# Main stage: spreading the chunk loads over the units and shortening the lead of the x split

A Trainium2 kernel in raw Bass, reviewed for correctness before it was run.

## The reference

~~~python
import numpy as np
import jax
import jax.numpy as jnp
def _softmax(x, axis=-1):
    return jax.nn.softmax(x, axis=axis)
def _gelu(x):
    return jax.nn.gelu(x, approximate=True)
def _silu(x):
    return jax.nn.silu(x)
def _sigmoid(x):
    return jax.nn.sigmoid(x)
def _layernorm(x, axis=-1, eps=1e-5):
    m = jnp.mean(x, axis=axis, keepdims=True)
    v = jnp.var(x, axis=axis, keepdims=True)
    return (x - m) / jnp.sqrt(v + eps)
def _scatter_add(tgt, idx, src, axis=0):
    return tgt.at[idx].add(src)
def _segment_sum(src, seg, n):
    return jax.ops.segment_sum(src, seg, n)
kernel_name = 'mk_conv_seq_d2_conv_nchw16_695aad'
def setup_inputs(seed: int = 0):
    np.random.seed(seed)
    _w = jnp.asarray
    def _rec_inputs():
        import jax
        import jax.numpy as jnp
        _gk = jax.random.key(seed)
        x = -7.109e-05 + 0.9999 * jax.random.normal(jax.random.fold_in(_gk, 1), (16, 16, 512, 512), jnp.float32)
        return x
    x = _rec_inputs()
    def _L0_conv_setup():
        import jax, jax.numpy as jnp
        import numpy as np
        def _conv2d_same(x, w, b):
            y = jax.lax.conv_general_dilated(x, w, window_strides=(1, 1), padding=((1, 1), (1, 1)), dimension_numbers=('NCHW', 'OIHW', 'NCHW'))
            return y + b[None, :, None, None]
        key = jax.random.key(seed)
        ks = jax.random.split(key, 5)
        B, C, H, W = (16, 16, 512, 512)
        K = 3
        bound = float(np.sqrt(1.0 / (C * K * K)))
        x = jax.random.normal(ks[0], (B, C, H, W), dtype=jnp.float32)
        w1 = jax.random.uniform(ks[1], (C, C, K, K), minval=-bound, maxval=bound, dtype=jnp.float32)
        b1 = jax.random.uniform(ks[2], (C,), minval=-bound, maxval=bound, dtype=jnp.float32)
        w2 = jax.random.uniform(ks[3], (C, C, K, K), minval=-bound, maxval=bound, dtype=jnp.float32)
        b2 = jax.random.uniform(ks[4], (C,), minval=-bound, maxval=bound, dtype=jnp.float32)
        return {'x': x, 'w1': w1, 'b1': b1, 'w2': w2, 'b2': b2}
    _L0_conv_all = _L0_conv_setup()
    _L0_conv_in = {k: v for k, v in _L0_conv_all.items() if k in ('w1', 'b1', 'w2', 'b2', )}
    del _L0_conv_all
    def _L1_conv_setup():
        import jax, jax.numpy as jnp
        import numpy as np
        WL = 8
        LOSS_TH = 10.0
        BIT = 8
        def _round(x):
            return jnp.round(x)
        def part_quant1(x, mx, bitwidth, en=1):
            if en == 1:
                lsb = 2.0 ** (_round(jnp.log2(mx / 2.0 ** (bitwidth - 1))) + 1.0)
            else:
                lsb = 2.0 ** (_round(jnp.log2(mx / 2.0 ** bitwidth)) + 1.0)
            return _round(x / lsb) * lsb
        key = jax.random.key(seed)
        x = jax.random.normal(key, (1, 16, 1024, 1024), dtype=jnp.float32)
        return {'x': x}
    _L1_conv_all = _L1_conv_setup()
    _L1_conv_in = {k: v for k, v in _L1_conv_all.items() if k in ()}
    del _L1_conv_all
    return {
        "x": x,
        "L0_conv_w1": _L0_conv_in["w1"],
        "L0_conv_b1": _L0_conv_in["b1"],
        "L0_conv_w2": _L0_conv_in["w2"],
        "L0_conv_b2": _L0_conv_in["b2"],
    }
def reference(x, L0_conv_w1, L0_conv_b1, L0_conv_w2, L0_conv_b2):
    import jax
    import jax.numpy as jnp
    def _L0_conv_ref(x, w1, b1, w2, b2):
        import jax, jax.numpy as jnp
        import numpy as np
        def _conv2d_same(x, w, b):
            y = jax.lax.conv_general_dilated(x, w, window_strides=(1, 1), padding=((1, 1), (1, 1)), dimension_numbers=('NCHW', 'OIHW', 'NCHW'))
            return y + b[None, :, None, None]
        out = _conv2d_same(x, w1, b1)
        out = jax.nn.relu(out)
        out = _conv2d_same(out, w2, b2)
        return out + x
    def _L1_conv_ref(x):
        import jax, jax.numpy as jnp
        import numpy as np
        WL = 8
        LOSS_TH = 10.0
        BIT = 8
        def _round(x):
            return jnp.round(x)
        def part_quant1(x, mx, bitwidth, en=1):
            if en == 1:
                lsb = 2.0 ** (_round(jnp.log2(mx / 2.0 ** (bitwidth - 1))) + 1.0)
            else:
                lsb = 2.0 ** (_round(jnp.log2(mx / 2.0 ** bitwidth)) + 1.0)
            return _round(x / lsb) * lsb
        B, N, H, W = x.shape
        wl = WL
        Wb, Hb = (W // wl, H // wl)
        x_left = jnp.pad(x[..., :W - 1], ((0, 0), (0, 0), (0, 0), (1, 0)))
        xc = x - x_left
        In_max = jnp.abs(xc).max()
        x1 = part_quant1(xc, In_max, BIT, en=1)
        b = x1.reshape(B, N, H, Wb, wl).transpose(0, 1, 3, 2, 4)
        c = b.reshape(B, N, Wb, Hb, wl, wl).transpose(0, 2, 3, 1, 4, 5)
        d = c.reshape(B, Wb, Hb, N, wl * wl).transpose(0, 1, 2, 4, 3)[0]
        d1 = jnp.swapaxes(d, -1, -2)
        a1 = d1[:, :, 0:1, :]
        a2 = d1[:, :, 1:2, :]
        a3 = jnp.ones_like(a1)
        a_base = jnp.concatenate([a1, a2, a3], axis=2)
        flat = ((a1.max(-1) - a1.min(-1)).squeeze(-1) < 1e-06) & ((a2.max(-1) - a2.min(-1)).squeeze(-1) < 1e-06)
        ATA = jnp.einsum('whik,whjk->whij', a_base, a_base)
        det = jnp.linalg.det(ATA)
        eye3 = jnp.eye(3, dtype=x.dtype)
        ATA = jnp.where((det == 0)[..., None, None], eye3, ATA)
        ATA_inv = jnp.linalg.inv(ATA)
        base = ATA_inv @ a_base
        p = base @ d
        r = jnp.swapaxes(a_base, -1, -2) @ p
        r1 = part_quant1(jnp.swapaxes(r, -1, -2), In_max, BIT, en=1)
        loss_sum = ((d1 - r1) ** 2).sum(-1)
        rr = jnp.where((loss_sum <= LOSS_TH)[..., None], r1, d1)
        rr = jnp.where(flat[:, :, None, None], d1, rr)
        rr = rr.reshape(Wb, Hb, N, wl, wl).transpose(2, 1, 3, 0, 4).reshape(N, H, W)[None]
        return rr + x_left
    def _gn(v, G=8, eps=1e-5):
        B_, C_, H_, W_ = v.shape
        g = v.reshape(B_, G, C_ // G, H_, W_)
        m = jnp.mean(g, axis=(2, 3, 4), keepdims=True)
        s = jnp.var(g, axis=(2, 3, 4), keepdims=True)
        return ((g - m) / jnp.sqrt(s + eps)).reshape(v.shape)
    def _ln_c(v, eps=1e-6):
        m = jnp.mean(v, axis=1, keepdims=True)
        s = jnp.var(v, axis=1, keepdims=True)
        return (v - m) / jnp.sqrt(s + eps)
    def _ln_t(v, eps=1e-5):
        m = jnp.mean(v, axis=-1, keepdims=True)
        s = jnp.var(v, axis=-1, keepdims=True)
        return (v - m) / jnp.sqrt(s + eps)
    def _to_tokens(v):
        B_, C_, H_, W_ = v.shape
        return v.reshape(B_, C_, H_ * W_).transpose(0, 2, 1)
    def _from_tokens(t, like):
        B_, C_, H_, W_ = like.shape
        return t.transpose(0, 2, 1).reshape(B_, C_, H_, W_)
    x = _L0_conv_ref(x, L0_conv_w1, L0_conv_b1, L0_conv_w2, L0_conv_b2)
    x = _L1_conv_ref(x)
    return x
_drawn_inputs = setup_inputs
def setup_inputs(seed=0):
    import zlib
    import numpy as np
    out = dict(_drawn_inputs(seed))
    spreads = {}
    factors = {}
    for name, (base, spread) in spreads.items():
        noise = np.random.default_rng([zlib.crc32(name.encode()), seed]).standard_normal(out[name].shape)
        drawn = base * np.exp(spread * noise) if base else spread * noise
        out[name] = jnp.asarray(drawn.astype(out[name].dtype))
    for name, factor in factors.items():
        out[name] = (out[name] * factor).astype(out[name].dtype)
    return out
~~~

## The kernel before

This version passed the check below.

Parts that the change does not touch are left out, as marked.

~~~python
from contextlib import ExitStack, nullcontext
import concourse.bass as bass
from concourse import mybir
F32 = mybir.dt.float32
F32R = mybir.dt.float32r
BF16 = mybir.dt.bfloat16
U8 = mybir.dt.uint8
I32 = mybir.dt.int32
ALU = mybir.AluOpType
ACT = mybir.ActivationFunctionType
AX = mybir.AxisListType
B, C, H, W = 16, 16, 512, 512
BR = 6
KR = BR + 2
OFF = -H % BR
BANDS = (H + OFF) // BR
PY = C * BR
RING = 6
RP = 3
AHEAD = 2
LEAD = 3
LX = 5
TURNS = (BANDS - 2) // RING - 1
LOADED = 3 * 16
STORED = 2 * 16
IMAGES = B - 1
STEP = 2
UNITS = STEP * IMAGES
XR, HR, CR, YR = 10, 5, 15, 5
P1R, P2R = 5, 3
STATS = 9
LEAD1, LEADH, LEADX = 3, 4, 7
CHUNK = 16
CHUNKS = H // CHUNK
CW = 128
NW = W // CW
WB = CW // 8
MAGIC = 1.5 * 2.0 ** 23
LOSS_TH = 10.0
class Band:
    def __init__(self, off, turn):
        self.n = turn * RING + off
        self.slot = off % RING
        self.ring_turn = turn + off // RING
        self.row = turn * (RING * BR) + (off * BR - OFF)
        self.off = off
        self.first, self.last = off == 0, off == BANDS - 1
def bands(eng):
    yield Band(0, 0)
    with eng.Fori(0, TURNS) as turn:
        for u in range(RING):
            yield Band(1 + u, turn)
    for off in range(1 + TURNS * RING, BANDS):
        yield Band(off, 0)
class Unit:
    def __init__(self, step, j, chunks):
        self.j, self.n = j, step * UNITS + j
        self.half, self.place = divmod(j, IMAGES)
        self.image = 1 + self.place
        self.band = step * STEP + self.half
        self.row = step * (STEP * BR) + (self.half * BR - OFF)
        static = isinstance(step, int)
        self.first, self.last = static and self.band == 0, static and self.band == BANDS - 1
        self.step = step
        self.chunks = chunks[self.half]
    def turn(self, ring, ahead=0):
        return self.step * (UNITS // ring) + (self.j + ahead) // ring
    def kind(self, ahead=0):
        if not isinstance(self.step, int):
            return 0
        return kind((self.n + ahead) // IMAGES)
def units(eng, chunk_work):
    def step(u, chunk, chunks):
        work = chunk_work(chunk) if chunk is not None else iter(())
        at = next(work, None)
        for j in range(UNITS):
            yield Unit(u, j, chunks)
            while at == j:
                at = next(work, None)
        assert at is None
    yield from step(0, 1, (1, 1))
    with eng.Fori(1, CHUNKS - 1) as u:
        yield from step(u, u + 1, (u, u + 1))
    with eng.Fori(CHUNKS - 1, BANDS // STEP - 1) as u:
        yield from step(u, None, (CHUNKS - 1, CHUNKS))
    yield from step(BANDS // STEP - 1, None, (CHUNKS, CHUNKS))
def is_zero(n):
    return isinstance(n, int) and n == 0
def kind(off):
    return {0: 1, BANDS - 1: 2}.get(off % BANDS, 0)
class Program:
    def __init__(self, nc, ctx):
        self.nc, self.ctx = nc, ctx
        self.stage_names = iter(range(9))
    def sem(self, name):
        return self.ctx.enter_context(self.nc.semaphore(name))
    def sb(self, name, shape, dt=F32, ctx=None):
        return (ctx or self.ctx).enter_context(self.nc.sbuf_tensor(name, shape, dt))
def only_if(eng, flag):
    return nullcontext() if flag is None else eng.If(eng.value_load(flag, min_val=0, max_val=1) != 0)
def build(nc, x, w1, b1, w2, b2, out):
    with ExitStack() as ctx:
        p = Program(nc, ctx)
        p.x, p.out = x, out
        p.y0_scr = nc.dram_tensor("y0_scratch", [C, H, W + 1], F32, kind="Internal").ap()
        p.rr_scr = nc.dram_tensor("rr_scratch", [C, H, W], F32, kind="Internal").ap()
        p.stat_scr = nc.dram_tensor("stat_scratch", [H // 8, NW, STATS, WB], F32, kind="Internal").ap()
        p.w1h, p.w1l, p.w2h, p.w2l = (p.sb(n, [128, 3, 128], F32R) for n in ("w1h", "w1l", "w2h", "w2l"))
        p.bias1 = p.sb("bias1", [128, 3])
        p.keep1 = p.sb("keep1", [128, 3])
        p.bias2 = p.sb("bias2", [128, 1])
        p.keep_y = p.sb("keep_y", [128, 1])
        p.amax0 = p.sb("amax0", [128, 1])
        p.amax1 = p.sb("amax1", [128, 1])
        p.amax = p.sb("amax", [128, 1])
        p.scales = p.sb("scales", [128, 4])
        p.flag = p.sb("flag", [1, 1], I32)
        weights_stage(p, w1, b1, w2, b2)
        image0_stage(p)
        bases_stage(p, p.amax0, None)
        main_stage(p, "a", None)
        verdict_stage(p)
        bases_stage(p, p.amax, p.flag[0:1, 0:1])
        main_stage(p, "b", p.flag[0:1, 0:1])
def weights_stage(p, w1, b1, w2, b2):
    nc = p.nc
    with ExitStack() as ctx:
        taps1 = p.sb("taps1", [128, 3, 128], F32, ctx)
        taps2 = p.sb("taps2", [128, 3, 128], F32, ctx)
        ones = p.sb("ones", [128, 1], F32, ctx)
        cleared = p.sem("taps_cleared")
        taps_in = p.sem("taps_in")
        masks = p.sem("masks")
        w_split = p.sem("w_split")
        block = ctx.enter_context(nc.Block())
        loads = 12 + 8 + 2 + 2
        def columns(r, first, last):
            lo, hi = max(r - 2, first), min(r + 1, last)
            return lo, hi, slice(2 - r + lo, 2 - r + hi)
        @block.sync
        def _(sp):
            sp.wait_ge(cleared, 1)
            for r in range(KR):
                rows = slice(r, PY, BR) if r < BR else slice(PY + r - BR, 128, 2)
                for first, last, shift in ((0, BR, 0), (BR - 2, BR, 2)):
                    lo, hi, taps = columns(r, first, last)
                    if lo < hi:
                        dst = taps1[rows, :, (lo + shift) * C:(hi + shift) * C]
                        sp.dma_start(dst, w1[:, :, taps, :].rearrange("i k y o -> i k (y o)")).then_inc(taps_in, 16)
        @block.scalar
        def _(act):
            act.wait_ge(cleared, 1)
            for r in range(KR):
                q = (r - 2) % KR * C
                lo, hi, taps = columns(r, 0, BR)
                act.dma_start(taps2[q:q + C, :, lo * C:hi * C],
                              w2[:, :, taps, :].rearrange("i k y o -> i k (y o)")).then_inc(taps_in, 16)
            act.dma_start(p.bias1[:, 0:1], b1.rearrange("(a c) -> a c", a=1).broadcast_to([KR, C])).then_inc(taps_in, 16)
            act.dma_start(p.bias2[0:PY, :], b2.rearrange("(c a) -> c a", a=1).broadcast_to([C, BR])).then_inc(taps_in, 16)
            act.wait_ge(masks, 1)
            for j in range(OFF, BR):
                act.dma_start(p.keep_y[j:PY:BR, :], ones[0:C, :]).then_inc(taps_in, 16)
        @block.gpsimd
        def _(pool):
            nc.gpsimd.memset(ones[:, :], 1.0).then_inc(masks, 1)
            nc.gpsimd.memset(p.keep1[:, :], 1.0).then_inc(masks, 1)
            pool.wait_ge(masks, 2)
            nc.gpsimd.affine_select(out=p.keep1[:, 1:2], in_=p.keep1[:, 1:2], compare_op=ALU.is_ge, fill=0.0,
                                    base=-(OFF - 1) * C, pattern=[[0, 1]], channel_multiplier=1).then_inc(masks, 1)
            nc.gpsimd.affine_select(out=p.keep1[:, 2:3], in_=p.keep1[:, 2:3], compare_op=ALU.is_ge, fill=0.0,
                                    base=(BR - 1) * C - 1, pattern=[[0, 1]], channel_multiplier=-1).then_inc(masks, 1)
        @block.vector
        def _(dve):
            nc.vector.memset(taps1[:, :, :], 0.0)
            nc.vector.memset(taps2[:, :, :], 0.0)
            nc.vector.memset(p.keep_y[:, :], 0.0)
            nc.vector.memset(p.bias2[:, :], 0.0).then_inc(cleared, 1)
            nc.vector.memset(p.w2h[:, :, :].bitcast(F32), 0.0).then_inc(w_split, 1)
            nc.vector.memset(p.w2l[:, :, :].bitcast(F32), 0.0).then_inc(w_split, 1)
            dve.wait_ge(taps_in, loads * 16)
            dve.wait_ge(masks, 4)
            dve.wait_ge(w_split, 2)
            for c in (1, 2):
                nc.vector.tensor_tensor(out=p.bias1[:, c:c + 1], in0=p.bias1[:, 0:1], in1=p.keep1[:, c:c + 1],
                                        op=ALU.mult)
            taps2_v = taps2[:, :, 0:PY].rearrange("p k (j o) -> p k o j", j=BR)
            w2h_v = p.w2h[:, :, 0:PY].rearrange("p k (o j) -> p k o j", j=BR)
            w2l_v = p.w2l[:, :, 0:PY].rearrange("p k (o j) -> p k o j", j=BR)
            for k in range(3):
                nc.vector.tensor_copy(w2h_v[:, k], taps2_v[:, k])
            nc.vector.tensor_copy(p.w1h[:, :, :], taps1[:, :, :]).then_inc(w_split, 1)
            dve.wait_ge(w_split, 3)
            for k in range(3):
                nc.vector.tensor_tensor(out=w2l_v[:, k], in0=taps2_v[:, k], in1=w2h_v[:, k].bitcast(F32),
                                        op=ALU.subtract)
            nc.vector.tensor_tensor(out=p.w1l[:, :, :], in0=taps1[:, :, :], in1=p.w1h[:, :, :].bitcast(F32),
                                    op=ALU.subtract).then_inc(w_split, 1)
def image0_stage(p):
    nc = p.nc
    stage = ExitStack()
    NBS = BANDS
    def sem(name):
        return p.sem(f"{name}_0")
    def sb(name, shape, dt=F32):
        return p.sb(f"{name}_0", shape, dt, stage)
    xt = sb("xt", [128, RING, W])
    xh = sb("xh", [128, RING, W + 2], F32R)
    xl = sb("xl", [128, RING, W + 2], F32R)
    ht = sb("ht", [128, RING, W])
    hh = sb("hh", [128, RING, W + 2], F32R)
    hl = sb("hl", [128, RING, W + 2], F32R)
    yt = sb("yt", [128, RING, W + 1])
    diff = sb("diff", [128, 2, W + 1])
    part = sb("part", [128, 2])
    P1 = stage.enter_context(nc.psum_tensor("P1_0", [128, RP, W], F32))
    P2 = stage.enter_context(nc.psum_tensor("P2_0", [128, RP, W], F32))
# ... lines 217 to 235 left out
    def _(sp):
        sp.wait_ge(edges, 1)
        for b in bands(sp):
# ... lines 239 to 244 left out
            else:
                if b.last:
                    sp.wait_ge(x_zeroed, 2)
                sp.dma_start(xt[0:PY, s, :], p.x[0, :, bass.ds(b.row, BR), :]).then_inc(x_in[s], 48 if b.last else 32)
            if not b.last:
                sp.dma_start(xt[PY:128, s, :], p.x[0, :, bass.ds(b.row + BR, 2), :]).then_inc(x_in[s], 16)
        for i in range(LX):
            sp.wait_ge(y_done, NBS + i + 1)
            sp.sem_inc(x_in[(NBS + i) % RING], LOADED)
    @block.gpsimd
    def _(pool):
# ... lines 256 to 306 left out
    def _(pe):
# ... lines 308 to 314 left out
        def conv1(n, s, fresh, count=1):
            pe.wait_ge(x_split, n + 1)
            if not fresh:
                pe.wait_ge(h_ready, n + (1 - RP))
            conv(P1, s, xh, xl, p.w1h, p.w1l, conv1_done, count)
# ... lines 320 to 407 left out
def bases_stage(p, amax, flag):
# ... lines 409 to 415 left out
    HW = W // 2
# ... lines 417 to 431 left out
    def blocks(t):
        return t.rearrange("p r (b c) -> p b r c", c=8)
    @block.sync
    def _(sp):
        with only_if(sp, flag):
            for i in range(2):
                for half in range(2):
                    sp.dma_start(yb[64 * half:64 * half + 64, i, :, :],
                                 p.y0_scr[i, :, half * HW:half * HW + HW + 1].rearrange("(b r) w -> b r w", r=8)
                                 ).then_inc(y_in, 16)
            sp.wait_ge(ready, 2)
            for half in range(2):
                sp.dma_start(p.stat_scr[:, 2 * half:2 * half + 2, :, :],
                             laid[64 * half:64 * half + 64, :, :, :]).then_inc(stored, 16)
            sp.wait_ge(stored, 32)
    @block.scalar
    def _(act):
        with only_if(act, flag):
            act.wait_ge(ready, 1)
            for i in range(2):
                act.wait_ge(diffs, i + 1)
                nc.scalar.activation(tb[:, i, :, :], tb[:, i, :, :], ACT.Copy, bias=MAGIC,
                                     scale=p.scales[:, 1:2]).then_inc(steps, 1)
                act.wait_ge(steps, 3 * i + 1)
                nc.scalar.activation(ab[:, i, :, :], tb[:, i, :, :], ACT.Copy, bias=-MAGIC).then_inc(steps, 1)
                act.wait_ge(steps, 3 * i + 2)
                nc.scalar.activation(tb[:, i, :, :], ab[:, i, :, :], ACT.Square).then_inc(steps, 1)
    @block.gpsimd
    def _(pool):
        with only_if(pool, flag):
            pool.wait_ge(steps, 5)
            nc.gpsimd.tensor_tensor(out=p12[:, :, :], in0=ab[:, 0, :, :], in1=ab[:, 1, :, :],
                                    op=ALU.mult).then_inc(product, 1)
    @block.vector
    def _(dve):
        link = Chain(dve, links)
        S1, S2, I11, I12, I22, ML, NM64, M, keep = (st[:, i, :] for i in range(STATS))
        S11, S12, S22, C11, C12, C22, U, V, HIGH, LOW, FLAT = (st[:, STATS + i, :] for i in range(11))
        lsb, inv, lsb2 = p.scales[:, 0:1], p.scales[:, 1:2], p.scales[:, 2:3]
        def tt(o, a, b, op):
            link(nc.vector.tensor_tensor(out=o, in0=a, in1=b, op=op))
        def scalar(o, a, c, d, op0, op1=None):
            if d is None:
                link(nc.vector.tensor_scalar(o, a, c, None, op0))
            else:
                link(nc.vector.tensor_scalar(o, a, c, d, op0, op1))
        def reduced(dst, t, op=ALU.add):
            link(nc.vector.tensor_reduce(dst, blocks(t), op=op, axis=AX.XY))
        with only_if(dve, flag):
            power_of_two(nc, link, cs, lsb, amax)
            link(nc.vector.reciprocal(cs[:, 2:3], lsb))
            scalar(cs[:, 3:4], cs[:, 2:3], 1.25, None, ALU.mult)
            scalar(inv.bitcast(I32), cs[:, 3:4].bitcast(I32), 0x7F800000, None, ALU.bitwise_and)
            nc.vector.tensor_tensor(out=lsb2, in0=lsb, in1=lsb, op=ALU.mult).then_inc(ready, 1)
            dve.wait_ge(ready, 1)
            dve.wait_ge(y_in, 64)
            for i in range(2):
                nc.vector.tensor_tensor(out=tb[:, i, :, :], in0=yb[:, i, :, 1:HW + 1], in1=yb[:, i, :, 0:HW],
                                        op=ALU.subtract).then_inc(diffs, 1)
            for i, s, ss, f in ((0, S1, S11, FLAT), (1, S2, S22, V)):
                dve.wait_ge(steps, 3 * i + 2)
                reduced(s, ab[:, i])
                reduced(HIGH, ab[:, i], ALU.max)
                reduced(LOW, ab[:, i], ALU.min)
                dve.wait_ge(steps, 3 * i + 3)
                reduced(ss, tb[:, i])
                tt(HIGH, HIGH, LOW, ALU.subtract)
                scalar(HIGH, HIGH, lsb, None, ALU.mult)
                scalar(f, HIGH, 1e-6, None, ALU.is_lt)
            tt(U, FLAT, V, ALU.mult)
            scalar(keep, U, -1.0, 1.0, ALU.mult, ALU.add)
            dve.wait_ge(product, 1)
            reduced(S12, p12)
            for dst, s, q, r in ((C11, S11, S1, S1), (C12, S12, S1, S2), (C22, S22, S2, S2)):
                tt(U, q, r, ALU.mult)
                link(nc.vector.scalar_tensor_tensor(out=dst, in0=U, scalar=-1.0 / 64, in1=s, op0=ALU.mult, op1=ALU.add))
            tt(U, C11, C22, ALU.mult)
            tt(V, C12, C12, ALU.mult)
            tt(U, U, V, ALU.subtract)
            scalar(M, U, 0.0, None, ALU.is_equal)
            tt(U, U, M, ALU.add)
            link(nc.vector.reciprocal(V, U))
            scalar(U, M, -1.0, 1.0, ALU.mult, ALU.add)
            tt(V, V, U, ALU.mult)
            scalar(NM64, U, 1.0 / 64, None, ALU.mult)
            tt(I11, V, C22, ALU.mult)
            tt(I22, V, C11, ALU.mult)
            link(nc.vector.scalar_tensor_tensor(out=I12, in0=V, scalar=-1.0, in1=C12, op0=ALU.mult, op1=ALU.mult))
            scalar(ML, M, lsb2, None, ALU.mult)
            for g in range(2):
                link(nc.vector.tensor_copy(laid[:, g, :, :], st[:, 0:STATS, g * WB:(g + 1) * WB]))
            nc.vector.memset(cs[:, 0:1], 0.0).then_inc(ready, 1)
    stage.close()
def main_stage(p, tag, flag):
    nc = p.nc
    stage = ExitStack()
    NU = BANDS * IMAGES
    def sem(name):
        return p.sem(f"{name}_{tag}")
    def sb(name, shape, dt=F32):
        return p.sb(f"{name}_{tag}", shape, dt, stage)
    xt = sb("xt", [128, XR, W])
    xh = sb("xh", [128, HR, W + 2], F32R)
    xl = sb("xl", [128, HR, W + 2], F32R)
    ht = sb("ht", [128, CR, W])
    hh = sb("hh", [128, HR, W + 2], F32R)
    hl = sb("hl", [128, HR, W + 2], F32R)
    yt = sb("yt", [128, YR, W + 1])
    ot = sb("ot", [128, YR, W])
    rt = sb("rt", [128, STEP, W])
    zero = sb("zero", [32, W])
    diff = sb("diff", [128, 2, W + 1])
    part = sb("part", [128, 2])
    P1 = stage.enter_context(nc.psum_tensor(f"P1_{tag}", [128, P1R, W], F32))
    P2 = stage.enter_context(nc.psum_tensor(f"P2_{tag}", [128, P2R, W], F32))
    C2 = 0
    BASE1, BASE2, ALL = range(3)
    yb = sb("yb", [128, 3, 8, CW + 1])
    tb = sb("tb", [128, 3, 8, CW])
    bs = sb("bs", [128, STATS, WB])
    a1 = sb("a1", [128, 8, CW], BF16)
    a2 = sb("a2", [128, 8, CW], BF16)
    dq = sb("dq", [128, 8, CW], BF16)
    pa = sb("pa", [128, 8, CW])
    pb = sb("pb", [128, 8, CW])
    rr = sb("rr", [128, 8, CW])
    o0 = sb("o0", [128, 8, CW])
    st = sb("st", [128, 10, WB])
    msk = sb("msk", [128, WB], U8)
    edges = sem("edges")
    x_in = [sem(f"x_in{s}") for s in range(XR)]
    x_high = sem("x_high")
    x_split = sem("x_split")
    conv1_done = sem("conv1_done")
    h_ready = sem("h_ready")
    h_carried = sem("h_carried")
    h_high = sem("h_high")
    h_split = sem("h_split")
    conv2_done = sem("conv2_done")
    y_done = sem("y_done")
    y_diff = sem("y_diff")
    y_max = sem("y_max")
    first_max = sem("first_max")
    r_in = [sem(f"r_in{s}") for s in range(STEP)]
    added = sem("added")
    stored = [sem(f"stored{s}") for s in range(YR)]
    max_parts = sem("max_parts")
    max_done = sem("max_done")
    bs_in = sem("bs_in")
    b_in = [sem(f"b_in{i}") for i in range(3)]
    b_diff = sem("b_diff")
    b_scaled = sem("b_scaled")
    b_quant = sem("b_quant")
    b_prod2 = sem("b_prod2")
    b_coeff = sem("b_coeff")
    b_term2 = sem("b_term2")
    b_err = sem("b_err")
    b_err2 = sem("b_err2")
    b_proj = sem("b_proj")
    rr_raw = sem("rr_raw")
    rr_done = sem("rr_done")
    b_out = sem("b_out")
    rr_stored = sem("rr_stored")
    o0_stored = sem("o0_stored")
    links = sem("links")
    passed = sem("passed")
    passed_sp = sem("passed_sp")
    passed_act = sem("passed_act")
    def rows_of(t, k, w0, width):
        return t[:, bass.ds(k * CHUNK, CHUNK), w0:w0 + width].rearrange("c (b r) w -> c b r w", r=8)
    def blocks(t):
        return t[:, :, :].rearrange("p r (b c) -> p b r c", c=8)
    def pix(t):
        return t[:, :, :].rearrange("p r (b c) -> p r b c", c=8)
    def wide(c):
        return c.rearrange("p (a b c) -> p a b c", a=1, c=1).broadcast_to([128, 8, WB, 8])
    block = stage.enter_context(nc.Block())
    @block.sync
    def _(sp):
        def load_chunk(k):
            for i, unit in ((BASE1, 3), (BASE2, 6), (ALL, 12)):
                yield unit
                if not is_zero(k):
                    if i == BASE1:
                        sp.wait_ge(b_diff, k * 3)
                    elif i == ALL:
                        sp.wait_ge(b_out, k)
                    sp.sem_inc(passed_sp, 1)
                of = p.y0_scr if i == ALL else p.y0_scr[i:i + 1, :, :].broadcast_to([C, H, W + 1])
                for g in range(NW):
                    sp.dma_start(yb[32 * g:32 * g + 32, i, :, :], rows_of(of, k, g * CW, CW + 1)).then_inc(b_in[i], 16)
            yield 15
            for g in range(NW):
                stats = p.stat_scr[bass.ds(k * 2, 2), g, :, :].rearrange("b (a s) w -> a b s w", a=1)
                sp.dma_start(bs[32 * g:32 * g + 32, :, :], stats.broadcast_to([C, 2, STATS, WB])).then_inc(bs_in, 16)
        def load_result(b):
            s = b.half
            if b.first:
                sp.wait_ge(rr_stored, NW * 16)
                for r in range(OFF, BR):
                    sp.dma_start(rt[r:PY:BR, s, :], p.rr_scr[:, r - OFF, :]).then_inc(r_in[s], 16)
            else:
                if not is_zero(b.step):
                    sp.wait_ge(added, b.n - LEADX + (YR - IMAGES))
                    sp.sem_inc(passed_sp, 1)
                sp.wait_ge(rr_stored, b.chunks * (NW * 16))
                sp.sem_inc(passed_sp, 1)
                sp.dma_start(rt[0:PY, s, :], p.rr_scr[:, bass.ds(b.row, BR), :]).then_inc(r_in[s], STORED)
        with only_if(sp, flag):
            for _ in load_chunk(0):
                pass
            sp.wait_ge(edges, 2)
            for b in units(sp, load_chunk):
                s = b.j % XR
                sp.wait_ge(y_done, b.n + 1)
                sp.sem_inc(passed_sp, 1)
                if b.first:
                    for r in range(OFF, BR):
                        sp.dma_start(xt[r:PY:BR, s, :], p.x[b.image, :, r - OFF, :]).then_inc(x_in[s], 16)
                else:
                    sp.dma_start(xt[0:PY, s, :], p.x[b.image, :, bass.ds(b.row, BR), :]).then_inc(x_in[s], 32)
                rest = zero[:, :] if b.last else p.x[b.image, :, bass.ds(b.row + BR, 2), :]
                sp.dma_start(xt[PY:128, s, :], rest).then_inc(x_in[s], 16)
                if b.place == LEADX:
                    load_result(b)
            for i in range(LEADX):
                sp.wait_ge(y_done, NU + i + 1)
                sp.sem_inc(x_in[i], LOADED)
    @block.gpsimd
    def _(pool):
        def low(n, xs, s):
            pool.wait_ge(x_high, n + 1)
            nc.gpsimd.tensor_tensor(out=xl[:, s, 1:W + 1], in0=xt[:, xs, :], in1=xh[:, s, 1:W + 1].bitcast(F32),
                                    op=ALU.subtract).then_inc(x_split, 1)
        def chunk(k):
            for i, unit in ((BASE1, 4), (BASE2, 6), (ALL, 8)):
                yield unit
                if i == BASE1 and not is_zero(k):
                    pool.wait_ge(rr_done, k)
                pool.wait_ge(b_in[i], (k + 1) * (NW * 16))
                nc.gpsimd.tensor_tensor(out=tb[:, i, :, :], in0=yb[:, i, :, 1:CW + 1], in1=yb[:, i, :, 0:CW],
                                        op=ALU.subtract).then_inc(b_diff, 1)
            yield 10
            pool.wait_ge(b_quant, (k + 1) * 3)
            nc.gpsimd.tensor_tensor(out=pb[:, :, :], in0=dq[:, :, :], in1=a2[:, :, :], op=ALU.mult).then_inc(b_prod2, 1)
            yield 18
            pool.wait_ge(b_coeff, k + 1)
            nc.gpsimd.tensor_tensor(out=pix(pb), in0=pix(a2), in1=wide(st[:, C2, :]), op=ALU.mult).then_inc(b_term2, 1)
            yield 29
            pool.wait_ge(rr_done, k + 1)
            if not is_zero(k):
                pool.wait_ge(o0_stored, k * (NW * 16))
            nc.gpsimd.tensor_tensor(out=o0[:, :, :], in0=yb[:, ALL, :, 0:CW], in1=rr[:, :, :],
                                    op=ALU.add).then_inc(b_out, 1)
        with only_if(pool, flag):
            nc.gpsimd.memset(ht[PY:128, :, :], 0.0).then_inc(edges, 1)
            pool.wait_ge(edges, 2)
            for unit in chunk(0):
                if unit == 10:
                    for n in range(HR):
                        low(n, n, n)
                elif unit == 18:
                    for n in range(HR, LEADX):
                        low(n, n, n % HR)
            for b in units(pool, chunk):
                s = b.j % YR
                if b.place == 0:
                    pool.wait_ge(r_in[b.half], (b.step + 1) * STORED)
                pool.wait_ge(stored[s], (b.turn(YR) + 1) * STORED)
                pool.wait_ge(y_done, b.n + 1 + XR)
                nc.gpsimd.tensor_tensor(out=ot[0:PY, s, :], in0=rt[0:PY, b.half, :], in1=yt[0:PY, s, 0:W],
                                        op=ALU.add).then_inc(added, 1)
                low(b.n + LEADX, (b.j + LEADX) % XR, (b.j + LEADX) % HR)
            pool.wait_ge(max_parts, 1)
            nc.gpsimd.partition_all_reduce(p.amax1[:, :], part[:, 0:1], 128,
                                           bass.bass_isa.ReduceOp.max).then_inc(max_done, 1)
            pool.wait_ge(max_done, 1)
    @block.scalar
    def _(act):
        lsb, inv = p.scales[:, 0:1], p.scales[:, 1:2]
        def high(n, turn, xs, s):
            act.wait_ge(x_in[xs], (turn + 1) * LOADED)
            nc.scalar.activation(xh[:, s, 1:W + 1], xt[:, xs, :], ACT.Copy).then_inc(x_high, 1)
        def relu(n, j, k):
            act.wait_ge(conv1_done, n + 1)
            nc.scalar.activation(ht[0:PY, j % CR, :], P1[0:PY, j % P1R, :], ACT.Relu, bias=p.bias1[0:PY, k:k + 1],
                                 scale=p.keep1[0:PY, k:k + 1] if k else 1.0).then_inc(h_ready, 1)
            act.wait_ge(h_ready, n + 1)
            nc.scalar.activation(hh[:, j % HR, 1:W + 1], ht[:, j % CR, :], ACT.Copy).then_inc(h_high, 1)
        def carry(n, j, k):
            act.wait_ge(h_split, n + 1)
            nc.scalar.activation(ht[PY:128, j % CR, :], P1[PY:128, j % P1R, :], ACT.Relu,
                                 bias=p.bias1[PY:128, 2:3] if k == 2 else p.bias1[PY:128, 0:1],
                                 scale=p.keep1[PY:128, 2:3] if k == 2 else 1.0).then_inc(h_carried, 1)
        def chunk(k):
            yield 2
            if not is_zero(k):
                store_chunk(k - 1)
            for i, dst, unit in ((BASE1, a1, 5), (BASE2, a2, 7), (ALL, dq, 9)):
                yield unit
                act.wait_ge(b_diff, k * 3 + (i + 1))
                nc.scalar.activation(tb[:, i, :, :], tb[:, i, :, :], ACT.Copy, bias=MAGIC, scale=inv).then_inc(b_scaled, 1)
                act.wait_ge(b_scaled, k * 3 + (i + 1))
                nc.scalar.activation(dst[:, :, :], tb[:, i, :, :], ACT.Copy, bias=-MAGIC).then_inc(b_quant, 1)
            yield 10
            act.wait_ge(b_quant, k * 3 + 3)
            if not is_zero(k):
                act.wait_ge(rr_stored, k * (NW * 16))
                act.wait_ge(b_out, k)
            nc.scalar.activation(rr[:, :, :], dq[:, :, :], ACT.Copy, scale=lsb).then_inc(rr_raw, 1)
            yield 26
            act.wait_ge(b_err, k + 1)
            nc.scalar.activation(pb[:, :, :], pb[:, :, :], ACT.Square).then_inc(b_err2, 1)
            nc.scalar.activation(pa[:, :, :], pa[:, :, :], ACT.Copy, scale=lsb).then_inc(b_proj, 1)
            yield 29
            act.wait_ge(rr_done, k + 1)
            act.sem_inc(passed_act, 1)
            for g in range(NW):
                act.dma_start(rows_of(p.rr_scr, k, g * CW, CW), rr[32 * g:32 * g + 32, :, :]).then_inc(rr_stored, 16)
        def store_chunk(k):
            act.wait_ge(b_out, k + 1)
            act.sem_inc(passed_act, 1)
            for g in range(NW):
                act.dma_start(rows_of(p.out[0], k, g * CW, CW), o0[32 * g:32 * g + 32, :, :]).then_inc(o0_stored, 16)
        with only_if(act, flag):
            act.wait_ge(edges, 2)
            for unit in chunk(0):
                if unit == 10:
                    for n in range(HR):
                        high(n, 0, n, n)
                    for n in range(LEADH):
                        relu(n, n, 1)
                        if n:
                            carry(n - 1, n - 1, 1)
                    for n in range(HR, LEADX):
                        high(n, 0, n, n % HR)
            for b in units(act, chunk):
                s = b.j % YR
                relu(b.n + LEADH, b.j + LEADH, b.kind(LEADH))
                high(b.n + LEADX, b.turn(XR, LEADX), (b.j + LEADX) % XR, (b.j + LEADX) % HR)
                carry(b.n + (LEADH - 1), b.j + LEADH - 1, b.kind(LEADH - 1))
                act.wait_ge(added, b.n + 1 + YR)
                act.sem_inc(passed_act, 1)
                if b.first:
                    for r in range(OFF, BR):
                        act.dma_start(p.out[b.image, :, r - OFF, :], ot[r:PY:BR, s, :]).then_inc(stored[s], 16)
                else:
                    act.dma_start(p.out[b.image, :, bass.ds(b.row, BR), :], ot[0:PY, s, :]).then_inc(stored[s], STORED)
            store_chunk(CHUNKS - 1)
            for s in range(YR):
                act.wait_ge(stored[s], (NU // YR + 1) * STORED)
            act.wait_ge(o0_stored, CHUNKS * NW * 16)
            act.wait_ge(rr_stored, CHUNKS * NW * 16)
    @block.tensor
    def _(pe):
        def conv(P, high, low, wh, wl, done, count=1):
            last = None
            for k in range(3):
                nc.tensor.matmul(P, wh[:, k, :], high[:, k:k + W], start=(k == 0), stop=False)
                nc.tensor.matmul(P, wh[:, k, :], low[:, k:k + W], start=False, stop=False)
                last = nc.tensor.matmul(P, wl[:, k, :], high[:, k:k + W], start=False, stop=(k == 2))
            last.then_inc(done, count)
        def conv1(n, j, count=1):
            pe.wait_ge(x_split, n + 1)
            if not isinstance(n, int) or n >= P1R:
                pe.wait_ge(h_carried, n + (1 - P1R))
            conv(P1[:, j % P1R, :], xh[:, j % HR], xl[:, j % HR], p.w1h, p.w1l, conv1_done, count)
        def conv2(n, j):
            pe.wait_ge(h_split, n + 1)
            pe.wait_ge(y_done, n + (1 - P2R + XR))
            conv(P2[:, j % P2R, :], hh[:, j % HR], hl[:, j % HR], p.w2h, p.w2l, conv2_done)
        with only_if(pe, flag):
            pe.wait_ge(edges, 2)
            for n in range(CR):
                conv1(n, n)
                if n >= LEAD1:
                    conv2(n - LEAD1, n - LEAD1)
            with pe.Fori(1, NU // CR - 1) as turn:
                for j in range(CR):
                    conv1(turn * CR + j, j)
                    conv2(turn * CR + (j - LEAD1), (j - LEAD1) % CR)
            for n in range(NU - CR, NU):
                conv1(n, n % CR, 1 + LEADH if n == NU - 1 else 1)
                conv2(n - LEAD1, (n - LEAD1) % CR)
            for n in range(NU - LEAD1, NU):
                conv2(n, n % CR)
    @block.vector
    def _(dve):
# ... lines 820 to 827 left out
        def chunk(k):
# ... lines 829 to 885 left out
            dve.wait_ge(rr_raw, k + 1)
            dve.sem_inc(passed, 1)
            nc.vector.copy_predicated(pix(rr), wide(msk[:, :]), pix(pa)).then_inc(rr_done, 1)
            assert link.links == LINKS, link.links
# ... lines 890 to 893 left out
        with only_if(dve, flag):
# ... lines 895 to 906 left out
            dve.wait_ge(edges, 2)
            for n in range(LEAD1):
                low(n, n)
            for _ in chunk(0):
                pass
            for b in units(dve, chunk):
                low(b.n + LEAD1, b.j + LEAD1)
                s, k = b.j % YR, b.j % 2
                dve.wait_ge(conv2_done, b.n + 1)
# ... lines 916 to 936 left out
LINKS = 32
def kernel(**inputs):
# ... lines 939 to 950 left out
    args = [nc.dram_tensor(k, v.shape, F32, kind="ExternalInput").ap() for k, v in arrays.items()]
    out = nc.dram_tensor("out_0", (B, C, H, W), F32, kind="ExternalOutput").ap()
# ... lines 953 to 955 left out
~~~

## The change

The sync engine issued the four column-group loads of each base, of the full chunk and of the statistics in bursts, which held up the x loads queued behind them. The new `load_chunk` issues one load per unit, starting earlier for the two bases, and keeps the waits that guard buffer reuse in front of each group. `LEADX` drops from 7 to 6, so x is split into high and low parts one unit later and the band of `rr` is fetched one unit earlier.

~~~diff
--- before.py
+++ after.py
@@ -28,9 +28,9 @@
 UNITS = STEP * IMAGES
 XR, HR, CR, YR = 10, 5, 15, 5
 P1R, P2R = 5, 3
 STATS = 9
-LEAD1, LEADH, LEADX = 3, 4, 7
+LEAD1, LEADH, LEADX = 3, 4, 6
 CHUNK = 16
 CHUNKS = H // CHUNK
 CW = 128
 NW = W // CW
@@ -608,21 +608,21 @@
     block = stage.enter_context(nc.Block())
     @block.sync
     def _(sp):
         def load_chunk(k):
-            for i, unit in ((BASE1, 3), (BASE2, 6), (ALL, 12)):
-                yield unit
-                if not is_zero(k):
-                    if i == BASE1:
-                        sp.wait_ge(b_diff, k * 3)
-                    elif i == ALL:
-                        sp.wait_ge(b_out, k)
-                    sp.sem_inc(passed_sp, 1)
+            for i, unit in ((BASE1, 1), (BASE2, 5), (ALL, 12)):
                 of = p.y0_scr if i == ALL else p.y0_scr[i:i + 1, :, :].broadcast_to([C, H, W + 1])
                 for g in range(NW):
+                    yield unit + g
+                    if g == 0 and not is_zero(k):
+                        if i == BASE1:
+                            sp.wait_ge(b_diff, k * 3)
+                        elif i == ALL:
+                            sp.wait_ge(b_out, k)
+                        sp.sem_inc(passed_sp, 1)
                     sp.dma_start(yb[32 * g:32 * g + 32, i, :, :], rows_of(of, k, g * CW, CW + 1)).then_inc(b_in[i], 16)
-            yield 15
             for g in range(NW):
+                yield 16 + g
                 stats = p.stat_scr[bass.ds(k * 2, 2), g, :, :].rearrange("b (a s) w -> a b s w", a=1)
                 sp.dma_start(bs[32 * g:32 * g + 32, :, :], stats.broadcast_to([C, 2, STATS, WB])).then_inc(bs_in, 16)
         def load_result(b):
             s = b.half
~~~

## The check

The check is the build for the chip, then a run in the instruction-level simulator with its race detector on. The run must end, and the outputs must be finite and agree with the reference within bounds. The ways it can end:

A. it passes
B. a data race: two accesses to the same memory (SBUF, PSUM or DRAM) that nothing orders, a PSUM bank conflict among them
C. a semaphore race: a wait that different increments can meet, or an increment or clear that is not ordered with a wait and can change what the wait sees
D. deadlock or hang: instructions wait on each other for ever, whether the build finds the cycle, the simulator stops, or the run times out
E. NaN or inf turns up in an output or on the way
F. wrong values: finite, but they differ from the reference by more than the check allows
G. a read of memory that was never written or still holds another tile's data, or an access out of bounds
H. the build refuses the kernel: no space, an operand or instruction that the hardware rules do not allow, or a check of the builder such as low-precision accumulation
I. the chip stops the program with an error

## The review, before the run

**Generator positions.** `units` resumes the work only when `at == j` and asserts that it is used up. The new yields are 1–4, 5–8, 12–15 and 16–19. They strictly increase and stay below `UNITS` = 30, so every piece is emitted. `load_chunk(0)` is drained whole, as before.

**yb reuse.** The first load of BASE1 still follows `sp.wait_ge(b_diff, k * 3)`, which means all three subtractions of chunk k-1 are finished. That also covers BASE2. ALL still follows `sp.wait_ge(b_out, k)`. Groups g = 1..3 come later in the same instruction stream, so the g = 0 wait covers them.

**bs reuse.** The stats loads have no wait of their own. They follow the `b_out` wait at unit 12. `b_out` follows `rr_done`, which ends the Vector work of chunk k-1. This holds at 16–19 as it did at 15.

**b_in and bs_in counts.** Each gets 4 × 16 = 64 per chunk against `(k + 1) * (NW * 16)`. The next chunk's loads cannot start until the previous count was consumed, so partial counts do not mix.

**Sync engine progress.** Sync unit j needs y of unit j-10.
- Pool stage 4 needs sync unit 4, hence y(-6).
- Pool stage 6 needs sync unit 8, hence y(-2).
- Pool stage 8 needs sync unit 15, hence y(5).
- The last stats load needs y(9). The hidden Vector code must therefore not wait on `bs_in` before its unit 9. The coefficients need quantised data from ScalarE stage 9 and feed `b_coeff` at Pool stage 18, so the wait should fall later. This is the least visible place.

**Step 0.** Sync now waits for `b_diff` 3 after loading only x0 and x1. Pool reaches those subtractions from `load_chunk(0)` alone, without x. At unit 6 it waits for `rr_stored` 64, by which time x0..x6 are issued. The prologue needs x0..x5 only, and x6 is there for ScalarE unit 0.

**xh and xl, ring of 5.** `high(b.n + 6)` overwrites the slot of b.n+1. In the same unit `relu(b.n + 4)` has already waited for conv1 of b.n+4, so the readers are finished. Pool's `low` follows `x_high` and inherits that. In the prologue `high(5)` follows `relu(3)`, hence conv1(0).

**Pipeline cycle with lead 6.** conv1(n) needs `low(n)` from Pool unit n-6, which needs y(n-6). conv2(n-6) comes after conv1(n-3) in PE order, so no cycle closes. ScalarE unit m needs conv1(m+4), hence Pool unit m-2, while it has already waited for add m-1. Vector unit p needs Pool unit p-3 through x. It already needed add p-2 through ScalarE, so the shorter lead is not the binding limit, at Pool stages 18 and 29 included.

**rt.** `load_result` runs at places 6 of both halves, units 6 and 21. The `added` target is N0 + 5 - 15 for band start N0. With the preset of five that the other `added` waits imply, units through N0-16 have been added, the last users of that half. The first such wait is 36 - 6 - 10 = 20, not negative. `rr_stored` needs u or u+1 chunks, both stored by ScalarE stage 29 of the previous step. Rows up to 12u+1 and 12u+7 lie inside them.

**x_in tail.** ScalarE runs on to n = NU+5. NU = 1290 is a multiple of 10, so these are slots 0..5, and the closing loop increments exactly six. Each reaches 129·48 + 48 = 130·48. `turn(XR, LEADX)` gives 3·step + (j+6)//10, which is n // 10. The extra `relu` count uses `LEADH` and is untouched.

**Rest.** PSUM rings, h rings, numerics, shapes and allocations do not depend on the change.

Chances: A 92%, B 2%, C 1%, D 3%, E 0.3%, F 0.7%, G 0.5%, H 0.4%, I 0.1%.

Forecast: A

## The result

The version passed the check.

## Which parts matter

Each of these was run through the same check:

- the change without its part at lines 32 to 32 (from `LEAD1, LEADH, LEADX = 3, 4, 7`) of the kernel before: passed the check
- the change without its part at lines 612 to 625 (from `for i, unit in ((BASE1, 3), (BASE2, 6), (ALL, 12)):`) of the kernel before: passed the check

## Why

The version passed, and it also passed with either part taken out. The new load positions hold at LEADX = 7, and LEADX = 6 holds with the old bursts, so neither part depends on the other for correctness.

**Positions of the loads.** After its first `next`, which runs to the first yield, `units` resumes the generator only in `while at == j`, after the body of unit j. The yields are 1–4, 5–8, 12–15 and 16–19: never decreasing and below 30, so all sixteen loads are emitted. Had the statistics started at 14, the sequence would step back from 15 to 14 and `assert at is None` would stop the build (not run).

**Reuse of `yb` and `bs`.** The waits moved into `if g == 0 and not is_zero(k):`, in front of the first load of each group, and the other three follow in the same instruction stream.
- `sp.wait_ge(b_diff, k * 3)` covers both bases, because it counts all three subtractions of chunk k-1.
- `sp.wait_ge(b_out, k)` covers the full chunk and also `bs`: Pool adds into `o0` only after `rr_done`.
- A guard on `g == 3` would have let three loads overwrite `yb` while it might still be read (not run).

**Counts.** Four loads still give 64 per chunk against `(k + 1) * (NW * 16)`. The next chunk's loads wait until those counts have been used, so loads of two chunks cannot make up one count.

**How far Sync may run ahead.** Sync unit j waits for y(j-10).
- The last loads of the bases and the full chunk sit at 4, 8 and 15, and need y(-6), y(-2) and y(5).
- The Pool stages that wait for them, at 4, 6 and 8, come after their own unit's y.
- A full-chunk load at unit 21 would need y(11), which depends on `relu(14)` in ScalarE unit 10. ScalarE reaches that unit only after its wait for add 9, while Pool would still be held at stage 8. That would close a cycle (not run).

**The shorter lead.**
- In ScalarE unit m, `relu(m+4)` comes before `high(m+6)`. It needs `high(m+4)`, which was issued in unit m-2. LEADX = 4 would put `high(m+4)` after that `relu`. The prologue covers `range(HR)` whatever the lead, so item 4 would also be issued twice and the counts would no longer match the data (not run).
- For the ring of five, `high(m+6)` overwrites the slot of m+1, and `relu(m+4)` has already waited past conv1(m+1).
- `b.place == LEADX` and `b.n - LEADX + (YR - IMAGES)` use the same name. The wait therefore still means "everything through N0-16 is added", N0 being the band's first unit.
- The tail also follows the constant: `for i in range(LEADX)` raises slots 0–5, the ones `high(1290)` to `high(1295)` wait on, to 130·48.

**Not settled.** The preset counts and most of the Vector chunk code are not printed. The passing runs show the whole works on the paths they took with these inputs. They do not show at which unit Vector waits on `bs_in`, or how much margin the loads have.

## On a chip

No run on a chip is shown, so whether spreading the loads saves any time is open. The Trainium skill's DMA page says only a DMA's full semaphore count proves its data landed, and warns about DMAs in flight that share a semaphore; Pool waits for all four loads' 64 on `b_in[i]` before it reads `yb`, and the next chunk's loads come after that. The wait on `bs_in` is not printed.

## The review in hindsight

The forecast of A was right. The deciding step turned each load position into the y that Sync must have seen ("Pool stage 8 needs sync unit 15, hence y(5)"). Set against the y that the waiting Pool stage already has, y(8) at stage 8, this rules out a hang between Sync and Pool over those loads; the review left that comparison to the reader.

The second useful step followed LEADX through the printed places that depend on it: the ring of five, the `added` target, the prologue and the tail of six increments.

The review named the Vector wait on `bs_in` as the least visible place and put a bound on it: not before unit 9. That was as far as the printed lines allowed, and the pass is consistent with it. No real flaw shows.

## What to carry to other kernels

When a burst of loads is spread over later positions in a stream, check that the reuse wait still precedes the first load. Then work out what the last load's position makes its issuer wait for, and compare that with what the consumer has already passed. When a lead constant changes, list every use of it: ring slot, prologue, wait target and tail count. When several DMAs share a semaphore, check that the reader waits for the sum of all of them and that DMAs of two batches cannot make up one count.
